# A change to a kernel

A Trainium2 kernel in Tile for eight cores. Each change is traced through the code before it is run; then its result is given, and at the end why.

## The inputs

From the reference program:

~~~python
kernel_name = 'mk_hybrid_d1_jaxref_r8_34913c'
~~~

The reference program's inputs, by name, type and shape, before any split over the cores:

~~~text
L0_attn_a_x: bfloat16 [16, 256, 128]
L0_attn_a_rms_w: bfloat16 [128]
L0_attn_a_in_W: bfloat16 [128, 512]
L0_attn_a_in_b: bfloat16 [512]
L0_attn_a_conv_w: bfloat16 [256, 4]
L0_attn_a_conv_b: bfloat16 [256]
L0_attn_a_A_log: bfloat16 [256, 16]
L0_attn_a_dbc_W: bfloat16 [256, 48]
L0_attn_a_dbc_b: bfloat16 [48]
L0_attn_a_dup_W: bfloat16 [16, 256]
L0_attn_a_dup_b: bfloat16 [256]
L0_attn_a_out_W: bfloat16 [256, 128]
L0_attn_a_out_b: bfloat16 [128]
L0_attn_b_W_in: bfloat16 [512, 128]
L0_attn_b_b_in: bfloat16 [512]
L0_attn_b_W_out: bfloat16 [128, 128]
L0_attn_b_b_out: bfloat16 [128]
L0_ffn_gate_w: bfloat16 [16, 128]
L0_ffn_expert_bias: bfloat16 [16]
L0_ffn_w_gate: bfloat16 [16, 128, 128]
L0_ffn_w_up: bfloat16 [16, 128, 128]
L0_ffn_w_down: bfloat16 [16, 128, 128]
L0_ffn_shared_gate_w: bfloat16 [128, 128]
L0_ffn_shared_up_w: bfloat16 [128, 128]
L0_ffn_shared_down_w: bfloat16 [128, 128]
~~~

## The kernel

This version passes the check below. Lines that stand in the diff are not repeated here, as marked.

~~~python
import numpy as np
import ml_dtypes
import concourse.bass as bass
from concourse import mybir
BF = mybir.dt.bfloat16
F32 = mybir.dt.float32
HF = mybir.dt.float16
# ... lines 8 to 13 stand in the diff
    nc = tc.nc
    V, S, G, T, Q = nc.vector, nc.scalar, nc.gpsimd, nc.tensor, nc.sync
    bf = ml_dtypes.bfloat16
    NB, NT, E = 2, 256, 16
    x_in = ins["L0_attn_a_x"]
    out = outs[0]
    ident_d = nc.inline_tensor(np.eye(128, dtype=np.float32).astype(bf), name="ident_c")
    cst = tc.sbuf_pool(name="cst", bufs=1)
    wk = tc.sbuf_pool(name="wk", bufs=2)
    one = tc.sbuf_pool(name="one", bufs=1)
# ... lines 24 to 30 stand in the diff
        for b in range(NB):
            x0 = cst.tile([128, 2, 128], BF, name=f"x0_{b}")
            Q.dma_start(out=x0[:], in_=x_in[b, :, :].rearrange("(p c) d -> p c d", c=2))
            x0s.append(x0)
        ident = cst.tile([128, 128], BF, name="ident")
        S.dma_start(out=ident[:], in_=ident_d[:, :])
        inW = cst.tile([128, 512], BF, name="inW")
        S.dma_start(out=inW[:], in_=ins["L0_attn_a_in_W"][:, :])
        cwb = wk.tile([128, 256, 4], BF, name="cwb", tag="hc", bufs=4)
        S.dma_start(out=cwb[:], in_=ins["L0_attn_a_conv_w"][:, :].unsqueeze(0).to_broadcast([128, 256, 4]))
        def col(name, key, n):
            t = cst.tile([128, n], BF, name=name)
            Q.dma_start(out=t[:], in_=ins[key][:].rearrange("(n p) -> p n", p=128))
            return t
        rmsw_b = col("rmsw_b", "L0_attn_a_rms_w", 1)
        inb_b = col("inb_b", "L0_attn_a_in_b", 4)
        cvb_b = col("cvb_b", "L0_attn_a_conv_b", 2)
        cwn_b = cst.tile([128, 2, 4], BF, name="cwn_b")
        Q.dma_start(out=cwn_b[:], in_=ins["L0_attn_a_conv_w"][:, :].rearrange("(h p) k -> p h k", p=128))
        dbcW = cst.tile([128, 2, 49], BF, name="dbcW")
        V.memset(dbcW[:], 0.0)
        dsrc = ins["L0_attn_a_dbc_W"][:, :].rearrange("(h p) n -> p h n", p=128)
        S.dma_start(out=dbcW[:, :, 0:16], in_=dsrc[:, :, 0:16])
        S.dma_start(out=dbcW[:, :, 17:49], in_=dsrc[:, :, 16:48])
        dbcb = cst.tile([49, 1], BF, name="dbcb")
        V.memset(dbcb[:], 1.0)
        Q.dma_start(out=dbcb[0:16, :], in_=ins["L0_attn_a_dbc_b"][0:16].rearrange("(n o) -> n o", o=1))
        Q.dma_start(out=dbcb[17:49, :], in_=ins["L0_attn_a_dbc_b"][16:48].rearrange("(n o) -> n o", o=1))
        dupW = cst.tile([17, 256], BF, name="dupW")
        S.dma_start(out=dupW[0:16, :], in_=ins["L0_attn_a_dup_W"][:, :])
        S.dma_start(out=dupW[16:17, :], in_=ins["L0_attn_a_dup_b"][:].rearrange("(o n) -> o n", o=1))
        alog = cst.tile([128, 2, 16], BF, name="alog")
        Q.dma_start(out=alog[:], in_=ins["L0_attn_a_A_log"][:, :].rearrange("(h p) n -> p h n", p=128))
        def bcrow(name, key, n, eng=Q):
            t = cst.tile([128, n], BF, name=name)
            eng.dma_start(out=t[:], in_=ins[key][:].unsqueeze(0).to_broadcast([128, n]))
            return t
        outb = bcrow("outb", "L0_attn_a_out_b", 128, S)
        outW = cst.tile([128, 2, 128], BF, name="outW")
        mhalf = cst.tile([128, 4], F32, name="mhalf")
        G.memset(mhalf[:], -0.5)
        AT4 = []
        for i in range(8):
            t = cst.tile([128, 4, NT], F32, name=f"adec{i}")
# ... lines 75 to 81 stand in the diff
        inb = cst.tile([128, 4], F32, name="inb")
        cwn = cst.tile([128, 2, 4], F32, name="cwn")
        corr = cst.tile([128, 2, 3], F32, name="corr")
        x1b = cst.tile([128, 2], F32, name="x1b")
        dbcbf = cst.tile([49, 1], F32, name="dbcbf")
        negA = cst.tile([128, 2, 16], F32, name="negA")
        WT = {nm: cst.tile([128, 17, 128], BF, name=nm + "_T") for nm in ("w_gate", "w_up", "w_down")}
        WinT = cst.tile([128, 512], BF, name="WinT")
        WoT = cst.tile([128, 128], BF, name="WoT")
        gwT = cst.tile([128, 16], BF, name="gwT")
        eb2 = cst.tile([128, 16], F32, name="eb2")
        bin_r = cst.tile([1, 512], BF, name="bin_r")
        late = {}
        def late_loads():
            Q.dma_start(out=outW[:], in_=ins["L0_attn_a_out_W"][:, :].rearrange("(h p) n -> p h n", p=128))
            late["ebias"] = bcrow("ebias", "L0_ffn_expert_bias", 16)
            late["bout"] = bcrow("bout", "L0_attn_b_b_out", 128)
            V.tensor_scalar(out=eb2[:], in0=late["ebias"][:], scalar1=2.0, scalar2=None, op0=ALU.mult)
            Q.dma_start(out=bin_r[:], in_=ins["L0_attn_b_b_in"][:].rearrange("(o n) -> o n", o=1))
            Q.dma_start_transpose(out=gwT[:], in_=ins["L0_ffn_gate_w"][:, :])
            for nm in ("w_gate", "w_up", "w_down"):
                Q.dma_start_transpose(out=WT[nm][:, 16, :], in_=ins["L0_ffn_shared_" + nm[2:] + "_w"][:, :])
                Q.dma_start_transpose(out=WT[nm][:, 0:16, :].rearrange("d e i -> d (e i)"),
                                      in_=ins["L0_ffn_" + nm][:, :, :].rearrange("e i d -> (e i) d"))
# ... lines 106 to 124 stand in the diff
            for i, (mu, ad) in enumerate(rows):
                V.tensor_scalar(out=ve[:, :, i:i + 1], in0=mv[:, :, 1:2], scalar1=mu, scalar2=ad, op0=ALU.mult, op1=ALU.add)
            rs = wk.tile([128, 2, n], F32, name="rs" + nm)
            G.tensor_tensor(out=rs[:].rearrange("p c n -> p (c n)"), in0=ve[:].rearrange("p c n -> p (c n)"),
                            in1=mhalf[:, 0:2 * n], op=ALU.pow)
            return mv, rs
        def normed(x, mv, rs, i, nm, dt=HF):
            t = wk.tile([128, 2, 128], dt, name=nm, bufs=1 if dt == F32 else 2)
            for c in range(2):
                V.tensor_scalar(out=t[:, c, :], in0=x[:, c, :], scalar1=mv[:, c, 0:1], scalar2=rs[:, c, i:i + 1],
                                op0=ALU.subtract, op1=ALU.mult)
            return t
        def transp2(src, nm):
            ps = pw.tile([128, 2, 128], HF, name="tps" + nm, tag="w")
# ... lines 139 to 157 stand in the diff
            V.tensor_tensor(out=corr[:, :, 1:2], in0=corr[:, :, 2:3], in1=cwn[:, :, 1:2], op=ALU.add)
# ... lines 159 to 218 stand in the diff
                S.activation(out=AT4[g][:, n, 1:], in_=m["dl"][:, hf, 1:], func=AF.Exp,
                             scale=negA[:, hf, 4 * q + n:4 * q + n + 1])
        def mamba_group(m, g):
            hf, q = divmod(g, 4)
            dx, BC = m["dx"], m["BC"]
            if g == 0:
# ... lines 225 to 259 stand in the diff
            for c in range(2):
                T.matmul(out=pgt[:, c, :], lhsT=xT[:, 128 * c:128 * c + 128], rhs=gwT[:], start=True, stop=True)
# ... lines 262 to 275 stand in the diff
            V.reciprocal(out=sm[:], in_=sm[:])
            cb = wk.tile([128, 2, 16], HF, name="cb")
            V.scalar_tensor_tensor(out=cb[:], in0=sc[:], scalar=2.826, in1=sm[:].unsqueeze(2).to_broadcast([128, 2, 16]),
                                   op0=ALU.mult, op1=ALU.mult)
# ... lines 280 to 285 stand in the diff
            Q.dma_start(out=cd[:, :], in_=cT[:])
# ... lines 287 to 338 stand in the diff
            P4s = []
            for c in range(2):
# ... lines 341 to 350 stand in the diff
            s2 = wk.tile([128, 2, 32], F32, name="s2")
            V.reduce_sum(out=s2[:], in_=sq[:], axis=AX)
# ... lines 353 to 379 stand in the diff
                for j in range(4):
                    ph = pw.tile([128, 2, 256], F32, name="psq", tag="w")
# ... lines 382 to 393 stand in the diff
                d = ds[q // 2]
                o = 2 * (q % 2)
                S.activation(out=l[:], in_=d[:, o:o + 2], func=AF.Ln, bias=1e-4)
                S.activation(out=d[:, o:o + 2], in_=l[:], func=AF.Exp, scale=-2.0)
                for hd in range(2 * q, 2 * q + 2):
                    for qc in range(2):
                        for kc in range(2):
# ... lines 401 to 406 stand in the diff
            gr = wk.tile([128, 2, 16, 8], F32, name="gr", bufs=1)
            V.tensor_tensor(out=gr[:], in0=Gt[:], in1=rd[:].unsqueeze(3).to_broadcast([128, 2, 16, 8]), op=ALU.mult)
            O = wk.tile([128, 2, 16, 8], HF, name="O")
            V.tensor_tensor(out=O[:], in0=pav[:, :, :, 0:8], in1=gr[:], op=ALU.mult)
# ... lines 411 to 422 stand in the diff
            every = wk.tile([128, 8, 256], BF, name=f"every{b}", tag="dist", bufs=5)
            with tc.collective(replica_groups=[list(range(8))], shared_outs=[every[:]], sems=1) as cc:
                (recv,) = cc.sems
                cc.remote_dma_broadcast_einops(every[:], x[:].rearrange("p c d -> p (c d)"), remote_sem=recv, repeat="R p f -> S p R f")
# ... lines 427 to 471 stand in the diff
~~~

## The check

Each version is built for the chip and then run in the instruction-level simulator with its race detector on. The run must end, and the outputs must be finite and agree with the reference within bounds. A version can fail by a data race, a semaphore race, a deadlock, NaN or inf, wrong values, a read of memory that it has not written, or a refusal by the build. The simulator fills memory that was never written with NaN and refuses most reads of bytes that still belong to an earlier tile. Tile gives a tile its slot at its first write; tiles of one tag take their slots in the order in which the code first writes them, while other ready work may be reordered; a deadlock over slots is found when the kernel is built. The race detector takes semaphore waits and drains, with what follows from them, as order. Queue order serves between TensorE's matmuls and transposes, except in the row-tile case below; on another engine it does not order a compute instruction's write after an earlier compute instruction's read, whatever the distance. It also counts as data races, when nothing orders them, two engines on one PSUM bank and 32-partition quadrant, reads included; two matmuls from different row tiles of one tiling mode into one bank and quadrant; and two Pool instructions in which different Q7 cores both read or both write the same 16 partitions, the cores being counted from each operand's start partition. A wait on an engine's compute instruction covers its earlier compute instructions. Most reads of SBUF or PSUM bytes last written under another tensor's name are refused, padding included.

## Change 1, to the kernel above

~~~diff
--- before.py
+++ after.py
@@ -8,6 +8,7 @@
 ALU = mybir.AluOpType
 AF = mybir.ActivationFunctionType
 AX = mybir.AxisListType.X
+ET = mybir.EngineType
 def input_shard_spec():
     return {"L0_attn_a_x": (("core_a", "core_b", "hbm"), None, None)}
 def kernel(tc, ins, outs):
@@ -24,7 +25,7 @@
     pw = tc.psum_pool(name="pw", bufs=6)
     pa = tc.psum_pool(name="pa", bufs=2)
     with cst as cst, wk as wk, one as one, pw as pw, pa as pa, \
-            tc.manual_schedule(engines={mybir.EngineType.Activation, mybir.EngineType.SP}), \
+            tc.manual_schedule(engines={ET.Activation, ET.SP, ET.DVE, ET.Pool, ET.PE}), \
             nc.allow_low_precision("bf16 operands, fp32 accumulation"), \
             nc.allow_non_contiguous_dma(reason="small parameter loads"):
         x0s = []
@@ -75,7 +76,6 @@
             G.memset(t[:, :, 0:1], 0.0)
             AT4.append(t)
         ones1 = cst.tile([1, 128], BF, name="ones1")
-        G.memset(ones1[:], 1.0)
         identh = cst.tile([128, 128], HF, name="identh")
         rmsw = cst.tile([128, 1], F32, name="rmsw")
         Wc = cst.tile([128, 4, 256], HF, name="Wc")
@@ -106,19 +106,38 @@
             Q.dma_start_transpose(out=WinT[:], in_=ins["L0_attn_b_W_in"][:, :])
             Q.dma_start_transpose(out=WoT[:], in_=ins["L0_attn_b_W_out"][:, :])
         AF_ = cst.tile([128, 2, 2 * 16 * 32 + 2], BF, name="AQK")
-        G.memset(AF_[:], 0.0)
         AQ = AF_[:, 0, 2:1026].rearrange("p (c h r) -> p c h r", c=2, h=16)
         AK = AF_[:, 1, 0:1024].rearrange("p (c h r) -> p c h r", c=2, h=16)
-        G.memset(AQ[:, :, :, 10:12], 1.0)
-        G.memset(AK[:, :, :, 8:10], 0.25)
         Vgs = [cst.tile([128, 2, 16, 9], BF, name=f"Vg{b}") for b in range(NB)]
-        for b in range(NB):
-            G.memset(Vgs[b][:], 1.0)
-        def ln_stats(x, b, nm, rows):
+        def run(main, *fillers):
+            fillers = list(fillers)
+            while True:
+                try:
+                    w = next(main)
+                except StopIteration as e:
+                    return e.value
+                acc = 0.0
+                while acc < w and fillers:
+                    try:
+                        acc += next(fillers[0])
+                    except StopIteration:
+                        fillers.pop(0)
+        def seq(*fs):
+            for f in fs:
+                yield from f
+        def late_memsets():
+            G.memset(ones1[:], 1.0)
+            G.memset(AF_[:], 0.0)
+            G.memset(AQ[:, :, :, 10:12], 1.0)
+            G.memset(AK[:, :, :, 8:10], 0.25)
+            for b in range(NB):
+                G.memset(Vgs[b][:], 1.0)
+        def ln_stats(x, nm, rows):
             st = wk.tile([128, 2, 6], F32, name="st" + nm)
             mv = wk.tile([128, 2, 2], F32, name="mv" + nm)
             for c in range(2):
                 V.bn_stats(out=st[:, c, :], in_=x[:, c, :])
+            for c in range(2):
                 V.bn_aggr(out=mv[:, c, :], in_=st[:, c, :])
             n = len(rows)
             ve = wk.tile([128, 2, n], F32, name="ve" + nm)
@@ -139,19 +158,21 @@
             for c in range(2):
                 T.transpose(out=ps[:, c, :], in_=src[:, c, :], identity=identh[:])
             return ps
-        def pre_a(b):
+        def pre_stats(b):
             x0 = x0s[b]
             e1, e2 = 1e-5, 1e-6
-            mv, rs = ln_stats(x0, b, "A", [(1.0, e1), (1.0 + e2, e1 * e2)])
-            h = normed(x0, mv, rs, 1, "hA")
-            ps = transp2(h, "A")
+            mv, rs = ln_stats(x0, "A", [(1.0, e1), (1.0 + e2, e1 * e2)])
             hT = wk.tile([128, 3 + NT], HF, name="hT")
             V.memset(hT[:, 0:3], 0.0)
-            V.tensor_scalar(out=hT[:, 3:].rearrange("m (p c) -> m c p", c=2), in0=ps[:], scalar1=rmsw[:], scalar2=None, op0=ALU.mult)
             return dict(b=b, x0=x0, mv=mv, rs=rs, hT=hT)
+        def pre_h(m):
+            h = normed(m["x0"], m["mv"], m["rs"], 1, "hA")
+            m["tp"] = transp2(h, "A")
+        def pre_hT(m):
+            V.tensor_scalar(out=m["hT"][:, 3:].rearrange("m (p c) -> m c p", c=2), in0=m["tp"][:], scalar1=rmsw[:], scalar2=None, op0=ALU.mult)
+        def wc(k):
+            V.tensor_tensor(out=Wc[:, k, :], in0=inW[:, 0:256], in1=cwb[:, :, k], op=ALU.mult)
         def consts():
-            for k in range(4):
-                V.tensor_tensor(out=Wc[:, k, :], in0=inW[:, 0:256], in1=cwb[:, :, k], op=ALU.mult)
             V.tensor_copy(out=inb[:], in_=inb_b[:])
             V.tensor_tensor(out=cwn[:], in0=cwn_b[:], in1=inb[:, 0:2].unsqueeze(2).to_broadcast([128, 2, 4]), op=ALU.mult)
             V.tensor_copy(out=corr[:, :, 2:3], in_=cwn[:, :, 0:1])
@@ -159,60 +180,68 @@
             V.tensor_tensor(out=corr[:, :, 0:1], in0=corr[:, :, 1:2], in1=cwn[:, :, 2:3], op=ALU.add)
             V.tensor_tensor(out=x1b[:].unsqueeze(2), in0=corr[:, :, 0:1], in1=cwn[:, :, 3:4], op=ALU.add)
             V.tensor_tensor(out=x1b[:], in0=x1b[:], in1=cvb_b[:], op=ALU.add)
-        def pre_b(m):
-            b, x0, mv, rs, hT = m["b"], m["x0"], m["mv"], m["rs"], m["hT"]
+            V.tensor_copy(out=dbcbf[:], in_=dbcb[:])
+        def pre_px(m):
+            hT = m["hT"]
             px = pw.tile([128, 2, NT], F32, name="px", tag="w")
             for hf in range(2):
                 for k in range(4):
                     T.matmul(out=px[:, hf, :], lhsT=Wc[:, k, 128 * hf:128 * hf + 128], rhs=hT[:, k:k + NT], start=(k == 0), stop=(k == 3))
+            m["px"] = px
+        def pre_x1(m):
+            px = m["px"]
             V.tensor_tensor(out=px[:, :, 0:3], in0=px[:, :, 0:3], in1=corr[:], op=ALU.subtract)
-            x1 = wk.tile([128, 2, NT], HF, name="x1T")
+            x1 = m["x1"] = wk.tile([128, 2, NT], HF, name="x1T")
             for hf in range(2):
                 S.activation(out=x1[:, hf, :], in_=px[:, hf, :], func=AF.Silu, bias=x1b[:, hf:hf + 1])
+        def pre_dbc(m):
+            b, x1 = m["b"], m["x1"]
             pd = pw.tile([49, NT], F32, name="pd", tag="w")
             for hf in range(2):
                 T.matmul(out=pd[:], lhsT=dbcW[:, hf, :], rhs=x1[:, hf, :], start=(hf == 0), stop=(hf == 1))
             dbc = wk.tile([49, NT], HF, name="dbcT")
-            if b == 0:
-                V.tensor_copy(out=dbcbf[:], in_=dbcb[:])
             V.tensor_scalar(out=dbc[:], in0=pd[:], scalar1=dbcbf[:], scalar2=None, op0=ALU.add)
             bcd = nc.dram_tensor(f"bcd{b}", [32, NT], HF)
             Q.dma_start(out=bcd[:, :], in_=dbc[17:49, :])
-            BC = []
+            m["BC"] = BC = []
             for i in range(2):
                 t = wk.tile([128, 16, NT], HF, name=f"bc{i}", tag="bc", bufs=4)
                 for z in range(0, 16, 4):
                     Q.dma_start(out=t[:, z:z + 4, :], in_=bcd[16 * i + z:16 * i + z + 4, :].unsqueeze(0).to_broadcast([128, 4, NT]))
                 BC.append(t)
+            pu = m["pu"] = pw.tile([128, 2, NT], F32, name="pu", tag="w")
+            for hf in range(2):
+                T.matmul(out=pu[:, hf, :], lhsT=dupW[:, 128 * hf:128 * hf + 128], rhs=dbc[0:17, :], start=True, stop=True)
+        def pre_g(m):
             pg = pw.tile([128, 2, NT], F32, name="pg", tag="w")
             for hf in range(2):
-                T.matmul(out=pg[:, hf, :], lhsT=inW[:, 256 + 128 * hf:384 + 128 * hf], rhs=hT[:, 3:], start=True, stop=True)
-            sg = wk.tile([128, 2, NT], HF, name="sgT")
+                T.matmul(out=pg[:, hf, :], lhsT=inW[:, 256 + 128 * hf:384 + 128 * hf], rhs=m["hT"][:, 3:], start=True, stop=True)
+            sg = m["sg"] = wk.tile([128, 2, NT], HF, name="sgT")
             for hf in range(2):
                 S.activation(out=sg[:, hf, :], in_=pg[:, hf, :], func=AF.Silu, bias=inb[:, 2 + hf:3 + hf])
-            base = wk.tile([128, 2, 128], F32, name="baseA")
-            xn = normed(x0, mv, rs, 0, "xnA", F32)
-            G.tensor_tensor(out=base[:], in0=xn[:], in1=x0[:], op=ALU.add)
+        def pre_base(m):
+            base = m["base"] = wk.tile([128, 2, 128], F32, name="baseA", tag="base", bufs=3)
+            xn = normed(m["x0"], m["mv"], m["rs"], 0, "xnA", F32)
+            G.tensor_tensor(out=base[:], in0=xn[:], in1=m["x0"][:], op=ALU.add)
             G.tensor_tensor(out=base[:], in0=base[:], in1=outb[:].unsqueeze(1).to_broadcast([128, 2, 128]), op=ALU.add)
-            m.update(base=base, x1=x1, sg=sg, dbc=dbc, BC=BC)
-        def mamba_sp(m):
-            dbc, x1 = m["dbc"], m["x1"]
-            pu = pw.tile([128, 2, NT], F32, name="pu", tag="w")
-            for hf in range(2):
-                T.matmul(out=pu[:, hf, :], lhsT=dupW[:, 128 * hf:128 * hf + 128], rhs=dbc[0:17, :], start=True, stop=True)
-            ab = wk.tile([128, 2, NT], F32, name="ab", tag="sq", bufs=1)
-            for hf in range(2):
-                S.activation(out=ab[:, hf], in_=pu[:, hf], func=AF.Abs)
+        def sp_abs(m):
+            m["ab"] = ab = wk.tile([128, 2, NT], F32, name="ab", tag="sq", bufs=1)
+            for hf in range(2):
+                S.activation(out=ab[:, hf], in_=m["pu"][:, hf], func=AF.Abs)
+        def sp_log(m):
+            ab = m["ab"]
             for hf in range(2):
                 S.activation(out=ab[:, hf], in_=ab[:, hf], func=AF.Exp, scale=-1.0)
             for hf in range(2):
                 S.activation(out=ab[:, hf], in_=ab[:, hf], func=AF.Ln, bias=1.0)
-            dl = pw.tile([128, 2, NT], F32, name="dl", tag="w")
-            dx = wk.tile([128, 2, NT], HF, name="dx")
+        def sp_dl(m):
+            pu, ab = m["pu"], m["ab"]
+            m["dl"] = dl = pw.tile([128, 2, NT], F32, name="dl", tag="w")
+            m["dx"] = dx = wk.tile([128, 2, NT], HF, name="dx")
             for hf in range(2):
                 V.scalar_tensor_tensor(out=dl[:, hf], in0=pu[:, hf], scalar=0.0, in1=ab[:, hf], op0=ALU.max, op1=ALU.add)
-                V.tensor_tensor(out=dx[:, hf], in0=dl[:, hf], in1=x1[:, hf], op=ALU.mult)
-            m["dl"], m["dx"] = dl, dx
+            for hf in range(2):
+                V.tensor_tensor(out=dx[:, hf], in0=dl[:, hf], in1=m["x1"][:, hf], op=ALU.mult)
         def mamba_exps(m, g):
             hf, q = divmod(g, 4)
             for n in range(4):
@@ -225,35 +254,52 @@
                 m["py"] = pa.tile([128, 2, NT], F32, name="py", tag="a")
                 m["yg"] = wk.tile([128, 2, NT], HF, name="yg")
             py, yg = m["py"], m["yg"]
-            bx = wk.tile([128, 4, NT], HF, name="bx", bufs=4)
+            if g:
+                m["acc"]()
+            bx = wk.tile([128, 4, NT], HF, name="bx", bufs=3)
             V.tensor_tensor(out=bx[:], in0=BC[0][:, 4 * q:4 * q + 4, :],
                             in1=dx[:, hf, :].unsqueeze(1).to_broadcast([128, 4, NT]), op=ALU.mult)
+            yield 0.6
+            if g == 5:
+                V.tensor_tensor(out=yg[:, 0, :], in0=py[:, 0, :], in1=m["sg"][:, 0, :], op=ALU.mult)
             V.tensor_tensor_scan(out=bx[:].rearrange("p n t -> p (n t)"),
                                  data0=AT4[g][:].rearrange("p n t -> p (n t)"),
                                  data1=bx[:].rearrange("p n t -> p (n t)"),
                                  initial=0.0, op0=ALU.mult, op1=ALU.add)
             hc = wk.tile([128, 4, NT], HF, name="hc", bufs=4)
-            eng = V if g in (3, 7) else G
+            eng = V if g == 7 else G
             eng.tensor_tensor(out=hc[:], in0=bx[:], in1=BC[1][:, 4 * q:4 * q + 4, :], op=ALU.mult)
-            for n in range(4):
-                T.matmul(out=py[:, hf, :], lhsT=identh[:], rhs=hc[:, n, :],
-                         start=(q + n == 0), stop=(q == 3 and n == 3))
-            if q == 3:
-                V.tensor_tensor(out=yg[:, hf, :], in0=py[:, hf, :], in1=m["sg"][:, hf, :], op=ALU.mult)
+            def acc():
+                for n in range(4):
+                    T.matmul(out=py[:, hf, :], lhsT=identh[:], rhs=hc[:, n, :],
+                             start=(q + n == 0), stop=(q == 3 and n == 3))
+            m["acc"] = acc
+            if g == 7:
+                acc()
+            yield 2.2
+        def mamba_scan(m):
+            for g in range(8):
+                yield from mamba_group(m, g)
         def mamba_out(m):
             yg = m["yg"]
+            yield 1.0
+            V.tensor_tensor(out=yg[:, 1, :], in0=m["py"][:, 1, :], in1=m["sg"][:, 1, :], op=ALU.mult)
             po = pw.tile([128, 2, 128], F32, name="po", tag="w")
             for c in range(2):
                 for hf in range(2):
                     T.matmul(out=po[:, c, :], lhsT=yg[:, hf, :].rearrange("d (p c) -> d c p", c=2)[:, c, :], rhs=outW[:, hf, :],
                              start=(hf == 0), stop=(hf == 1))
-            x1o = wk.tile([128, 2, 128], F32, name="xres")
+            yield 0.8
+            x1o = wk.tile([128, 2, 128], F32, name="xres", tag="xr", bufs=4)
             V.tensor_tensor(out=x1o[:], in0=po[:], in1=m["base"][:], op=ALU.add)
             return x1o
-        def ffn_r(x, b, li, last):
-            mv, rs = ln_stats(x, b, "F", [(1.0, 1e-5)])
+        groups = [[16]] + [list(range(i, i + 2)) for i in range(0, 16, 2)]
+        def ffn(x, b, li, last):
+            mv, rs = ln_stats(x, "F", [(1.0, 1e-5)])
+            yield 0.8
             xn = normed(x, mv, rs, 0, "xnF")
             ps = transp2(xn, "F")
+            yield 0.6
             xT = wk.tile([128, 256], HF, name="xTF")
             V.tensor_copy(out=xT[:], in_=ps[:].rearrange("d c p -> d (c p)"))
             pgt = pw.tile([128, 2, 16], F32, name="pgt", tag="w")
@@ -262,14 +308,25 @@
             sc = wk.tile([128, 2, 16], F32, name="sc")
             S.preload_act_table_set("silu_and_others")
             S.activation(out=sc[:], in_=pgt[:], func=AF.Tanh, scale=0.5)
+            sg = wk.tile([128, 17, 256], HF, name="sgF")
+            def gate(g):
+                n = len(g)
+                ph = pw.tile([128, 2, 256], F32, name="ph", tag="w")
+                for i, e in enumerate(g):
+                    T.matmul(out=ph[:, i, :], lhsT=WT["w_gate"][:, e, :], rhs=xT[:], start=True, stop=True)
+                S.activation(out=sg[:, g[0]:g[0] + n, :], in_=ph[:, 0:n, :], func=AF.Silu)
+            for g in groups[:4]:
+                gate(g)
+            yield 0.8
             sel = wk.tile([128, 2, 16], F32, name="sel")
             V.tensor_tensor(out=sel[:], in0=sc[:], in1=eb2[:].unsqueeze(1).to_broadcast([128, 2, 16]), op=ALU.add)
             m8 = wk.tile([128, 2, 8], F32, name="m8")
             rep = wk.tile([128, 2, 16], F32, name="rep")
+            V.tensor_scalar(out=sc[:], in0=sc[:], scalar1=1.0, scalar2=1e-9, op0=ALU.add, op1=ALU.max)
             for c in range(2):
                 V.max(out=m8[:, c, :], in_=sel[:, c, :])
+            for c in range(2):
                 V.match_replace(out=rep[:, c, :], in_to_replace=m8[:, c, :], in_values=sel[:, c, :], imm_value=-3e38)
-            V.tensor_scalar(out=sc[:], in0=sc[:], scalar1=1.0, scalar2=1e-9, op0=ALU.add, op1=ALU.max)
             V.scalar_tensor_tensor(out=sc[:], in0=rep[:], scalar=-1e38, in1=sc[:], op0=ALU.is_lt, op1=ALU.mult)
             sm = wk.tile([128, 2], F32, name="sm")
             V.reduce_sum(out=sm[:], in_=sc[:], axis=AX)
@@ -280,6 +337,7 @@
             pc = pw.tile([16, 256], HF, name="pc", tag="w")
             for c in range(2):
                 T.transpose(out=pc[:, 128 * c:128 * c + 128], in_=cb[:, c, :], identity=identh[:])
+            yield 0.5
             cT = wk.tile([16, 256], HF, name="cT")
             V.tensor_copy(out=cT[:], in_=pc[:])
             cd = nc.dram_tensor(f"cd{b}_{li}", [16, 256], HF)
@@ -287,52 +345,52 @@
             cB = wk.tile([128, 16, 256], HF, name="cB", tag="bc", bufs=4)
             for z in range(0, 16, 4):
                 Q.dma_start(out=cB[:, z:z + 4, :], in_=cd[z:z + 4, :].unsqueeze(0).to_broadcast([128, 4, 256]))
-            return dict(x=x, xT=xT, cB=cB, last=last)
-        groups = [[16]] + [list(range(i, i + 2)) for i in range(0, 16, 2)]
-        def ffn_g(f):
-            xT = f["xT"]
-            sg = wk.tile([128, 17, 256], HF, name="sgF")
-            for g in groups:
-                n = len(g)
-                ph = pw.tile([128, 2, 256], F32, name="ph", tag="w")
-                for i, e in enumerate(g):
-                    T.matmul(out=ph[:, i, :], lhsT=WT["w_gate"][:, e, :], rhs=xT[:], start=True, stop=True)
-                S.activation(out=sg[:, g[0]:g[0] + n, :], in_=ph[:, 0:n, :], func=AF.Silu)
-            f["sg"] = sg
-        def ffn_d(f):
-            x, xT, cB, last, sg = f["x"], f["xT"], f["cB"], f["last"], f["sg"]
+            for g in groups[4:]:
+                gate(g)
             py = pa.tile([128, 2, 128], F32, name="pyF", tag="a")
-            first = True
-            tt = None
-            for gi, g in enumerate(groups):
+            first = [True]
+            def up(g, dst):
                 n = len(g)
                 pu = pw.tile([128, 2, 256], F32, name="puF", tag="w")
                 for i, e in enumerate(g):
                     T.matmul(out=pu[:, i, :], lhsT=WT["w_up"][:, e, :], rhs=xT[:], start=True, stop=True)
-                if g[0] % 4 == 0:
-                    tt = wk.tile([128, 4, 256], HF, name="ttF", bufs=4)
-                o = g[0] % 4
-                V.tensor_tensor(out=tt[:, o:o + n, :], in0=pu[:, 0:n, :], in1=sg[:, g[0]:g[0] + n, :], op=ALU.mult)
-                done = []
-                if g[0] == 16:
-                    done = [16]
-                elif o == 2:
-                    done = list(range(g[0] - 2, g[0] + 2))
-                    V.tensor_tensor(out=tt[:], in0=tt[:], in1=cB[:, g[0] - 2:g[0] + 2, :], op=ALU.mult)
-                for e in done:
-                    for c in range(2):
-                        T.matmul(out=py[:, c, :], lhsT=tt[:, e % 4, 128 * c:128 * c + 128], rhs=WT["w_down"][:, e, :],
-                                 start=first, stop=(e == 15), skip_group_check=True)
-                        first = False
-            xo = wk.tile([128, 2, 128], BF if last else F32, name="xfin" if last else "xres2")
+                V.tensor_tensor(out=dst[:, 0:n, :], in0=pu[:, 0:n, :], in1=sg[:, g[0]:g[0] + n, :], op=ALU.mult)
+            def down(e, src):
+                for c in range(2):
+                    T.matmul(out=py[:, c, :], lhsT=src[:, 128 * c:128 * c + 128], rhs=WT["w_down"][:, e, :],
+                             start=first[0], stop=(e == 15), skip_group_check=True)
+                    first[0] = False
+            tts = wk.tile([128, 1, 256], HF, name="ttS", tag=f"ttS{b}", bufs=1)
+            up(groups[0], tts[:])
+            down(16, tts[:, 0, :])
+            yield 0.3
+            def comb(q, t):
+                V.tensor_tensor(out=t[:], in0=t[:], in1=cB[:, 4 * q:4 * q + 4, :], op=ALU.mult)
+                for i in range(4):
+                    down(4 * q + i, t[:, i, :])
+            pend = []
+            for q in range(4):
+                t = wk.tile([128, 4, 256], HF, name="ttF", tag=f"ttF{b}", bufs=3)
+                up(groups[1 + 2 * q], t[:, 0:2, :])
+                up(groups[2 + 2 * q], t[:, 2:4, :])
+                pend.append((q, t))
+                if q >= 2:
+                    comb(*pend.pop(0))
+                yield 0.3
+            for p in pend:
+                comb(*p)
+            yield 0.8
+            xo = wk.tile([128, 2, 128], BF if last else F32, name="xfin" if last else "xres2", tag="xfin" if last else "xr", bufs=2 if last else 4)
             V.tensor_tensor(out=xo[:], in0=py[:], in1=x[:], op=ALU.add)
             return xo
         def attn_prep(x, b):
             Vg = Vgs[b]
             e1 = 1e-5
-            mv, rs = ln_stats(x, b, "B", [(1.0, e1), (1.0 + e1, e1 * e1)])
+            mv, rs = ln_stats(x, "B", [(1.0, e1), (1.0 + e1, e1 * e1)])
+            yield 1.1
             xn = normed(x, mv, rs, 1, "xnB")
             ps = transp2(xn, "B")
+            yield 0.5
             xT = wk.tile([128, 256], HF, name="xTB")
             V.tensor_copy(out=xT[:], in_=ps[:].rearrange("d c p -> d (c p)"))
             Gt = wk.tile([128, 2, 16, 8], HF, name="Gt")
@@ -341,10 +399,11 @@
                 pp = pw.tile([128, 512], F32, name="pp", tag="w")
                 T.matmul(out=pp[:], lhsT=ones1[:], rhs=bin_r[:], start=True, stop=False)
                 T.matmul(out=pp[:], lhsT=xT[:, 128 * c:128 * c + 128], rhs=WinT[:], start=False, stop=True)
-                P4 = pp[:].rearrange("t (h r i) -> t h r i", h=16, r=4)
-                P4s.append(P4)
-                V.tensor_scalar(out=AQ[:, c, :, 0:8], in0=P4[:, :, 0, :], scalar1=-2.0, scalar2=None, op0=ALU.mult)
-                V.tensor_copy(out=AK[:, c, :, 0:8], in_=P4[:, :, 1, :])
+                P4s.append(pp[:].rearrange("t (h r i) -> t h r i", h=16, r=4))
+            yield 0.6
+            for c in range(2):
+                V.tensor_scalar(out=AQ[:, c, :, 0:8], in0=P4s[c][:, :, 0, :], scalar1=-2.0, scalar2=None, op0=ALU.mult)
+                V.tensor_copy(out=AK[:, c, :, 0:8], in_=P4s[c][:, :, 1, :])
             sq = wk.tile([128, 2, 32, 8], F32, name="sq", tag="sq", bufs=1)
             for i, A_ in enumerate((AQ, AK)):
                 V.tensor_tensor(out=sq[:, i].rearrange("p (c h) r -> p c h r", c=2), in0=A_[:, :, :, 0:8], in1=A_[:, :, :, 0:8], op=ALU.mult)
@@ -353,27 +412,32 @@
             hi = AF_[:, :, 0:1024].rearrange("p s (g r) -> p s g r", r=32)
             V.tensor_copy(out=hi[:, :, :, 10], in_=s2[:])
             V.tensor_tensor(out=hi[:, :, :, 11], in0=s2[:], in1=hi[:, :, :, 10], op=ALU.subtract)
-            AT = []
+            pss = []
             for i, A_ in enumerate((AQ, AK)):
                 ps = pw.tile([128, 4, 256], BF, name="psT", tag="w")
                 for g in range(4):
                     for c in range(2):
                         T.transpose(out=ps[:, g, 128 * c:128 * c + 128],
                                     in_=A_[:, c, 4 * g:4 * g + 4, :].rearrange("p h r -> p (h r)"), identity=ident[:])
-                t = wk.tile([128, 4, 256], BF, name=f"AT{i}", bufs=2)
-                V.tensor_copy(out=t[:], in_=ps[:])
-                AT.append(t)
+                pss.append(ps)
             for c in range(2):
                 S.copy(out=Vg[:, c, :, 0:8], in_=P4s[c][:, :, 2, :])
                 S.copy(out=Gt[:, c, :, :], in_=P4s[c][:, :, 3, :])
             X = normed(x, mv, rs, 0, "XB", F32)
-            base = wk.tile([128, 2, 128], F32, name="baseB")
+            base = wk.tile([128, 2, 128], F32, name="baseB", tag="base", bufs=3)
             G.tensor_tensor(out=base[:], in0=X[:], in1=x[:], op=ALU.add)
             G.tensor_tensor(out=base[:], in0=base[:], in1=late["bout"][:].unsqueeze(1).to_broadcast([128, 2, 128]), op=ALU.add)
+            yield 1.0
+            AT = []
+            for i in range(2):
+                t = wk.tile([128, 4, 256], BF, name=f"AT{i}", bufs=2)
+                V.tensor_copy(out=t[:], in_=pss[i][:])
+                AT.append(t)
             return dict(AT=AT, Gt=Gt, Vg=Vg, base=base)
-        def attn_s(m):
+        def attn_s(m, on_act):
             AT = m["AT"]
             ds = m["ds"] = []
+            S.preload_act_table_set("sqrt_and_others")
             for g in range(4):
                 d = wk.tile([128, 4, 2, 256], BF, name="dist", bufs=5)
                 ds.append(d)
@@ -382,12 +446,16 @@
                     for kc in range(2):
                         T.matmul(out=ph[:, kc, :], lhsT=AT[1][32 * j:32 * j + 12, g, 128 * kc:128 * kc + 128],
                                  rhs=AT[0][32 * j:32 * j + 12, g, :], start=True, stop=True)
-                    V.tensor_scalar(out=d[:, j, :, :], in0=ph[:], scalar1=0.0, scalar2=None, op0=ALU.max)
+                    if j in on_act:
+                        S.activation(out=d[:, j, :, :], in_=ph[:], func=AF.Relu)
+                    else:
+                        V.tensor_scalar(out=d[:, j, :, :], in0=ph[:], scalar1=0.0, scalar2=None, op0=ALU.max)
                 S.activation(out=d[:], in_=d[:], func=AF.Sqrt)
+                yield 1.5 if on_act else 0.1
         def attn_w(m):
-            ds, Vg, Gt, base = m["ds"], m["Vg"], m["Gt"], m["base"]
+            ds, Vg = m["ds"], m["Vg"]
             S.preload_act_table_set("natural_log_exp_and_others")
-            pav = pa.tile([128, 2, 16, 9], F32, name="pav", tag="a")
+            pav = m["pav"] = pa.tile([128, 2, 16, 9], F32, name="pav", tag="a")
             first = True
             for q in range(8):
                 l = wk.tile([128, 2, 2, 256], F32, name="lw")
@@ -401,6 +469,8 @@
                             T.matmul(out=pav[:, qc, hd, :], lhsT=d[:, hd % 4, kc, 128 * qc:128 * qc + 128], rhs=Vg[:, kc, hd, :],
                                      start=first, stop=(kc == 1), skip_group_check=True)
                             first = False
+        def attn_post(m):
+            Gt, base, pav = m["Gt"], m["base"], m["pav"]
             rd = wk.tile([128, 2, 16], F32, name="rd")
             V.tensor_scalar(out=rd[:], in0=pav[:, :, :, 8], scalar1=1e-4, scalar2=None, op0=ALU.add)
             V.reciprocal(out=rd[:], in_=rd[:])
@@ -411,12 +481,14 @@
             ps = pw.tile([128, 2, 128], HF, name="tpsO", tag="w")
             for c in range(2):
                 T.transpose(out=ps[:, c, :], in_=O[:, c].rearrange("p h i -> p (h i)"), identity=identh[:])
+            yield 0.6
             OT = wk.tile([128, 2, 128], HF, name="OT")
             V.tensor_copy(out=OT[:], in_=ps[:])
             po = pw.tile([128, 2, 128], F32, name="poB", tag="w")
             for c in range(2):
                 T.matmul(out=po[:, c, :], lhsT=OT[:, c, :], rhs=WoT[:], start=True, stop=True)
-            xo = wk.tile([128, 2, 128], F32, name="xres3")
+            yield 0.6
+            xo = wk.tile([128, 2, 128], F32, name="xres3", tag="xr", bufs=4)
             V.tensor_tensor(out=xo[:], in0=po[:], in1=base[:], op=ALU.add)
             return xo
         def gather(x, b):
@@ -427,45 +499,73 @@
                 cc.wait_inc(recv, 16, acquire=[every[:]])
             o = out[:, :, :].rearrange("(r b) (p c) d -> b p r (c d)", b=2, c=2)
             Q.dma_start(out=o[b], in_=every[:])
+        S.preload_act_table_set("silu_and_others")
+        m0 = pre_stats(0)
+        m1 = pre_stats(1)
+        late_memsets()
         V.tensor_copy(out=identh[:], in_=ident[:])
         V.tensor_copy(out=rmsw[:], in_=rmsw_b[:])
-        m0 = pre_a(0)
+        pre_h(m0)
+        wc(0)
+        wc(1)
+        pre_hT(m0)
+        wc(2)
+        wc(3)
+        pre_px(m0)
+        pre_h(m1)
         consts()
-        pre_b(m0)
-        m1 = pre_a(1)
-        pre_b(m1)
+        pre_hT(m1)
+        pre_x1(m0)
+        pre_g(m0)
+        pre_dbc(m0)
+        pre_px(m1)
+        sp_abs(m0)
+        pre_x1(m1)
+        pre_g(m1)
         S.preload_act_table_set("natural_log_exp_and_others")
         S.activation(out=negA[:], in_=alog[:], func=AF.Exp)
         V.tensor_scalar(out=negA[:], in0=negA[:], scalar1=-1.0, scalar2=None, op0=ALU.mult)
-        mamba_sp(m0)
-        mamba_sp(m1)
+        pre_base(m0)
+        sp_log(m0)
+        sp_dl(m0)
+        pre_dbc(m1)
+        pre_base(m1)
         late_loads()
         for g in range(8):
             mamba_exps(m0, g)
-            mamba_group(m0, g)
-        xa = mamba_out(m0)
+            if g == 1:
+                sp_abs(m1)
+                sp_log(m1)
+        scan0 = mamba_scan(m0)
+        for g in range(4):
+            next(scan0)
+        sp_dl(m1)
+        for _ in scan0:
+            pass
         for g in range(8):
             mamba_exps(m1, g)
-        fa = ffn_r(xa, 0, 0, False)
-        ffn_g(fa)
-        xa = ffn_d(fa)
-        for g in range(8):
-            mamba_group(m1, g)
-        xb = mamba_out(m1)
-        aa = attn_prep(xa, 0)
-        fb = ffn_r(xb, 1, 0, False)
-        ffn_g(fb)
-        attn_s(aa)
-        xb = ffn_d(fb)
-        xa = attn_w(aa)
-        ab = attn_prep(xb, 1)
-        attn_s(ab)
-        fa = ffn_r(xa, 0, 1, True)
-        ffn_g(fa)
-        xa = ffn_d(fa)
-        gather(xa, 0)
-        xb = attn_w(ab)
-        fb = ffn_r(xb, 1, 1, True)
-        ffn_g(fb)
-        xb = ffn_d(fb)
+        scan1 = mamba_scan(m1)
+        xa = run(mamba_out(m0), scan1)
+        xa = run(ffn(xa, 0, 0, False), scan1)
+        aa = run(attn_prep(xa, 0), scan1)
+        run(attn_s(aa, (2, 3)), scan1)
+        attn_w(aa)
+        for _ in scan1:
+            pass
+        xb = run(mamba_out(m1))
+        def chain0():
+            x = yield from attn_post(aa)
+            x = yield from ffn(x, 0, 1, True)
+            res["xa"] = x
+        res = {}
+        c0 = chain0()
+        xb = run(ffn(xb, 1, 0, False), c0)
+        ab = run(attn_prep(xb, 1), c0)
+        for _ in c0:
+            pass
+        run(attn_s(ab, ()))
+        gather(res["xa"], 0)
+        attn_w(ab)
+        xb = run(attn_post(ab))
+        xb = run(ffn(xb, 1, 1, True))
         gather(xb, 1)
~~~

### Trace

1. The diff, hunk by hunk.
- `ET` is added, and `manual_schedule` now also covers DVE, Pool and PE.
- The memsets of `ones1`, `AF_`, `AQ`, `AK` and `Vgs` move into `late_memsets`.
- `run`/`seq` drive generators. `ln_stats` loses its argument `b`, and its loop is split.
- `pre_a`/`pre_b`/`mamba_sp` split into `pre_*` and `sp_*`, and `wc` comes out of `consts`. `dbcbf` moves to `consts`, `pu` to `pre_dbc`. `baseA` takes tag `base`, bufs 3.
- `mamba_group` delays its matmuls through `m["acc"]`. `bx` goes from 4 to 3 buffers; `yg` half 0 is made at g=5.
- `ffn` merges three functions. New tags are `ttS{b}` (1), `ttF{b}` (3) and `xr` (4).
- `attn_prep`, `attn_s` and `attn_post` become generators. Some Relus go to ScalarE.
- The main sequence is rewritten and interleaves batches.

2. All engines now follow code order. Could a slot's writer then stand ahead of the reader that frees the slot? Each tag needs its live tiles counted at every first write.

3. Tag `a`, 2 slots. `py` of m0 is first written by `acc` at g=1 and last read by `yg[:, 1, :]` in `mamba_out(m0)`, after that function's first yield. `py` of m1 comes during that yield and takes the second slot. `pyF` of `ffn(xa,0,0)` comes after `mamba_out(m0)` has ended, so it takes the first.

4. Where is scan1 when `pav` is allocated? `mamba_out` weights 1.0 and 0.8 draw g0 and g1 (0.6+2.2 each). In `ffn`, 0.8 draws g2, 0.6 the first part of g3, 0.8 its second part, 0.5 the first part of g4, 0.3 its second. The four q trips draw g5 and g6, and the last 0.8 draws g7, which calls `acc()` itself. `py` of m1 is then complete but still unread in half 1 until `mamba_out(m1)`, which follows `attn_w(aa)`. `pav` therefore needs the other slot, and `pyF` was freed by `xo`. Slots come from a free pool, not a fixed rotation, so `pav` gets it. Closed on that basis.

5. Next, `run(ffn(xb, 1, 0, False), c0)`: `py` of m1 is released by `mamba_out(m1)`, so one slot holds `pav` and one is free. `c0` begins with `attn_post(aa)`, which reads `pav` into `rd` and `O` in its first segment. The two `pyF` tiles then take both slots. The next `pav`, for ab, comes after `for _ in c0` and after both `xo`. Two live at most.

6. Tag `w`, 6 slots. In the prologue `pu` of m0 lives from `pre_dbc(m0)` to `sp_dl(m0)`; beside it stand `px`, `pg`, then `dl`. `dl` of m0 is read until `mamba_exps(m0,7)`, with `pu` of m1 beside it. At most four are alive. `attn_prep` holds two `pp` and two `psT` in one segment, and `c0` can hold one across a yield (`ps`, `pc` or `po`): five. `ffn` holds one across a yield and the filler one more, while `ph` and `puF` are read where they are made. Six suffice.

7. SBUF tags.
- `ttF{b}`: q=0,1,2 fill three; `comb` of q=0 is issued in trip 2, before trip 3 writes a fourth. Middle trip and last trip agree.
- `hc`, 4 slots: `acc` lags one group but is issued before the next group's `hc` is written, so one is live; `cwb` in the same tag is last read by `wc(3)`.
- `bx`, 3: written, scanned and read by `hc` inside its own group.
- `bc`, 4: two BC pairs, then `cB` after scan0 has released m0's pair; two `cB` later fit after scan1.
- `base`, 3: m0, m1, aa, then ab after m0 and m1 are read.
- `xr`, 4: the fifth tile comes after the first `ffn` ended.
- `sq`, 1: `ab` of m1 follows `sp_dl(m0)`, and `sq` follows `sp_dl(m1)`.
- `dist`, 5: four `d` of ab plus `every0`; `every1` after `attn_w(ab)`.
- The default pairs (`sgF`, `xTF`, `sc`, `cb`, `cT`) see two `ffn` at once at most.

8. Space: `ttF` 12 KiB against 8, `ttS` 1 more, `bx` 2 less, `base` 1 less, `xr` 2 less. Net growth is zero.

9. First writes before reads. `identh` and `rmsw` are copied before `pre_h(m0)`. All four `wc` precede `pre_px(m0)`. `consts()` precedes `pre_x1(m0)`, `pre_g` and `pre_dbc`, so `corr`, `x1b`, `inb`, `dbcbf` exist. `negA` precedes `mamba_exps`. `late_memsets` and `late_loads` precede `attn_prep` and `ffn`. `m["x1"]`, `m["pu"]`, `m["ab"]`, `m["sg"]` and `m["dx"]` are set before use; `sp_dl(m1)` precedes scan1 and `mamba_exps(m1)`.

10. Does `m["acc"]` capture the right group? `acc` closes over the locals of one `mamba_group` call, so `hf`, `q`, `hc` are that group's. At g=4 start it issues group 3, at g=5 start group 4 with `start=True` in half 1. The PSUM page of the Trainium skill says such a matmul clears the bank's bits, not its data. Half 0 has finished accumulating, so `yg[:, 0, :]` at g=5 reads good sums. That read and T's writes share a bank; Tile orders same-bank pairs of two engines.

11. `pyF`: `first[0]` starts only the first matmul; c=1 finds clear bits and overwrites. The order is 16, then 0 to 15, and e=15 is last. `groups[1+2q]` and `groups[2+2q]` give experts 4q to 4q+3, matching `cB[:, 4*q:4*q+4]`. All nine gates come before `up`.

12. `sc` is changed to `max(sc+1, 1e-9)` earlier, but after `sel` has read the tanh. Values stay.

13. Shared arrays: AT4 is rewritten by `mamba_exps(m1)` after scan0 is drained; `AF_` for ab is written after aa's transposes. Both WARs follow code order, which Tile tracks.

14. ScalarE: Relu from PSUM to bf16 is legal and is in every table set; Sqrt follows under the preloaded sqrt set. While two chains interleave, both use the silu set and plain copies. `attn_s(ab, ())` runs after `c0` is drained, so no set is swapped under another.

15. GpSimd: group 3's `hc` moves to it, all operands in SBUF from partition 0, so each Q7 core keeps its partitions. In `attn_s` each row tile j has its own `ph`.

16. The collective: `gather(res["xa"], 0)` now sits at a fixed place in every engine's order. All cores run the same order, and nothing before it needs anything after it. Its internal engine use is not printed.

17. Weighing: no slot, order or value fault was found. The riskiest access is `pav` in `attn_w(aa)` with `py` of m1 unread; the line that closes it is `V.tensor_tensor(out=xo[:], in0=py[:], in1=x[:], op=ALU.add)`, which freed the other slot. The forecast is a pass, with a slot deadlock as the residual risk.

Verdict before the run: it passes the check (chance of passing: 80 in 100).

### Result

The version passed the check.

## Why change 1 passed

A near version deadlocked:

~~~text
concourse.bass_interp.DeadlockException: Deadlock detected!
Tile ttF_1246 (needed by I-1250, InstTensorTensor from kernel.py::351) is waiting for a slot of tag 'ttF' (without tag= or offset=, a tile's tag is its name) of pool 'wk' (bufs=4); all of that tag's slots are held by ttF_1210, ttF_1219, ttF_1228, ttF_1237.
Tile puF_1301 (needed by I-1302, InstMatmult from kernel.py::350) is waiting for a slot of tag 'w' of pool 'pw' (bufs=6); all of that tag's slots are held by puF_1247, puF_1251, puF_1265, puF_1269, puF_1283, puF_1287.
If the tiles on a line above must be live at the same time, raise bufs= for their tag or give some of them another tag.
[cut]
~~~

From that version to this one (the hunks that bear on the fault; 9 others are left out):

~~~diff
--- before.py
+++ after.py
@@ -365,5 +371,5 @@
             pend = []
             for q in range(4):
-                t = wk.tile([128, 4, 256], HF, name="ttF", bufs=4)
+                t = wk.tile([128, 4, 256], HF, name="ttF", tag=f"ttF{b}", bufs=3)
                 up(groups[1 + 2 * q], t[:, 0:2, :])
                 up(groups[2 + 2 * q], t[:, 2:4, :])
~~~

The tightest place is `run(ffn(xb, 1, 0, False), c0)`, where `c0` runs the `ffn` of batch 0. The yield weights bring both `ffn` generators to their `ttS` yield together, and then each main trip over `q` draws one trip of the other. `comb(*pend.pop(0))` comes only at `q >= 2`, after the third `ttF` tile of its chain has been written, so each chain needs three.

The line that keeps this right is `t = wk.tile([128, 4, 256], HF, name="ttF", tag=f"ttF{b}", bufs=3)`: three slots for each batch.

The near version had one tag with `bufs=4`. Trips 0 and 1 of both chains take four slots: `ttF_1210`, `ttF_1219`, `ttF_1228`, `ttF_1237`. The ids step by 9, the length of a trip without `comb`. Trip 2 of the main chain then needs a fifth, `ttF_1246`. `I-1250`, the DVE multiply that fills it, stands in code order ahead of every `comb` that would free a slot.

The six held `puF` tiles follow from it: the multiplies that read them stand at or behind the blocked one.

The deciding rule is in the message: a tile waits while all slots of its tag are held. DVE order comes from `manual_schedule`, whose line in the near version is not printed. In the kernel before the change one `ffn_d` stood alone, its multiply by `cB` not delayed, with DVE outside the manual schedule.

On a chip. No chip run of this version is shown, and a pass in the simulator leaves that open.

The trace in hindsight. The forecast was right. Step 7 decided it: three `ttF` slots for a chain, with `comb` of q=0 issued before the fourth write. It did not say that the two chains run in step, which is why four shared slots were too few; step 17 ranked `pav` above it.

Step 3 is false in "`py` of m1 comes during that yield": its first write is the `acc` called at g=1 of `scan1`, drawn on `mamba_out`'s second yield (0.8); the first draws only g0.

The pacing of step 4 and the zero net growth of step 8 recount correctly. The pass settles the slot doubts of steps 4 to 7. Step 16 did not trace the collective's internal engine use, which is not printed.

To carry over. When two generators that share a tile tag are interleaved on engines kept in code order, add up the live tiles of both chains at each first write, the delayed consumers included, and compare the sum with `bufs`.
